# A change to a kernel

A Trainium2 kernel in raw Bass. Each change is traced through the code before it is run; then its result is given, and at the end why.

## The inputs

From the reference program:

~~~python
kernel_name = 'mk_decoder_postln_d1_seqx_r4_4a61b1'
~~~

The reference program's inputs, by name, type and shape:

~~~text
x: float32 [8, 112, 1024]
ctx_4096: float32 [8, 375, 1024]
L0_attn_Wq: float32 [1024, 1024]
L0_attn_Wk: float32 [1024, 1024]
L0_attn_Wv: float32 [1024, 1024]
L0_attn_Wo: float32 [1024, 1024]
L0_ffn_weight: float32 [1024, 1024]
L0_ffn_bias: float32 [1024]
L0_ffn_lora_A: float32 [3, 16, 1024]
L0_ffn_lora_B: float32 [3, 1024, 16]
L0_ffn_lora_start_indices: int32 [4]
~~~

## The kernel

This version passes the check below. Parts that the changes do not touch are left out, as marked.

~~~python
from contextlib import ExitStack
import numpy as np
import concourse.bass as bass
from concourse import mybir
F32 = mybir.dt.float32
F32R = mybir.dt.float32r
I32 = mybir.dt.int32
ALU = mybir.AluOpType
ACT = mybir.ActivationFunctionType
AX = mybir.AxisListType
P = 128
B = 8
S = 112
D = 1024
KT = D // P
HD = 64
PAIRS = D // (2 * HD)
HB = B // 2
HT = HB * S
LK = 375
LKP = LK + 1
CR = 125
CC = LK // CR
R = 16
NA = 3
RA = NA * R
BIAS_ROW = RA
SECOND = 64
EPS = 1e-5
MASKED = -2e9
WARM_UP = 6
SCORE_SCALE = 1.0 / (2.0 * HD ** 0.5)
TILES = B * S // P
HALF = D // 2
CJ = 4
CK = KT // CJ
NB = 8
A0, X0, W0, S0, F0 = 0, 57344, 114688, 155648, 192000
# ... lines 39 to 43 left out
WO = 2 * TILES
FIRST_HALF = 0
TURNS = ["a0", "a1", "a2", "b0", "b1", "a3", "b2", "a4", "a5", "b3", "a6", "b4", "b5", "b6", "b7"]
AT_TURN = {name: q for q, name in enumerate(TURNS)}
LOW = ["A0", "A1"]
def any_yet(n):
# ... lines 50 to 55 stand in the diff
    return slice(i * P, i * P + P)
def segments(i):
    t, out = i * P, []
    while t < i * P + P:
        b, s = divmod(t, S)
# ... lines 61 to 64 left out
def build(nc, x_feat, x_tok, qkv_w, wo_w, ffn_w, ctx_feat, ctx_tok, starts, rotary, causal,
          identity, route, out):
    st = ExitStack()
    with st:
        def at(name, shape, where, dt=F32):
            return nc.alloc_sbuf_tensor_at(name, shape, dt, offset=BASE + where)
        def sem(name):
            return st.enter_context(nc.semaphore(name))
        x1_rows = nc.dram_tensor("x1_rows", [B * S, D], F32, kind="Internal").ap()
# ... lines 74 to 84 left out
        qk = [[at(f"{n}{i}", [P, B, S], S0 + 7168 * i + 3584 * m)
               for m, n in enumerate(("q_feat", "k_feat"))] for i in range(2)]
        v_feat = at("v_feat", [P, B, S], S0 + 14336)
        v_tok = at("v_tok", [S, B, P], S0 + 17920)
        prob = [at(f"prob{i}", [S, HB, S], S0 + 22016 + 1792 * i) for i in range(4)]
# ... lines 90 to 108 stand in the diff
            size = 4
            for n in shape[1:]:
                size *= n
            spot[0] += -size % 32 + size
            return at(name, shape, spot[0] - (-size % 32 + size), dt)
        cprob_t = small("cprob_t", [CR, CC, S])
        ident = small("ident", [P, P])
# ... lines 116 to 121 left out
        sel = small("sel", [RA, B])
# ... lines 123 to 127 left out
        stats = small("stats", [P, 5, 2, 6])
        norm = [small("norm1", [P, TILES, 6]), small("norm2", [S, B, 6]), small("norm3", [P, TILES, 6])]
        ctop = small("ctop", [S, B, 4])
        assert spot[0] <= 212800, spot
        bank = [st.enter_context(nc.psum_tensor(f"bank{i}", [P, 512], F32)) for i in range(8)]
        PROD = bank[0:2]
        TURN = bank[2:4]
        SCORE = bank[4:6]
        HEADS = bank[6]
        GROUP = [bank[0], bank[7], bank[1]] + [bank[g % 2] for g in range(2 * WO - 3)]
        MIX = [bank[5], bank[7]]
        CSCORE = bank[4]
        CTURN = bank[6]
        const_in, warm_set = sem("const_in"), sem("warm_set")
# ... lines 142 to 154 left out
        heads_done, heads_rounded = sem("heads_done"), sem("heads_rounded")
        heads_rest = sem("heads_rest")
        routed, power_set = sem("routed"), sem("power_set")
        wo_in = [sem(f"wo_in{q}") for q in range(2 * NB)]
        wo_rounded, wo_rest = sem("wo_rounded"), sem("wo_rest")
        x_t_in = [sem(f"x_t_in{i}") for i in range(4)]
        group_done, wo_added, wo_stats = sem("group_done"), sem("wo_added"), sem("wo_stats")
        aggr = [sem(f"aggr{n}") for n in range(3)]
        var_set = [sem(f"var_set{n}") for n in range(3)]
# ... lines 164 to 191 stand in the diff
        @block.sync
        def _(sp):
# ... lines 194 to 204 left out
            for s in range(2, PAIRS):
                for w in range(2):
                    sp.wait_ge(w_mixed, 2 * (s - 2) + w + 1)
                    sp.dma_start(w_raw[w][:, :, :], qkv_w[s, w]).then_inc(w_in[w], 16)
                sp.wait_ge(w_rest, 3 * (s - 2) + 3)
# ... lines 210 to 338 stand in the diff
            i = TILES - 1
            for n in range(2):
                sp.wait_ge(last_ready[1 - n], 1)
                cols = slice(HALF * (1 - n), HALF * (1 - n) + HALF)
                sp.dma_start(out_rows[tile_of(i), cols], y_t[i % 3][:, cols]).then_inc(y_out[i % 3], 16)
# ... lines 344 to 347 left out
        def _(pe):
            def project_part(k, w, h, to):
                for a, b in ((w_hi[w], x_hi), (w_hi[w], x_lo), (w_lo[w], x_hi)):
                    last = pe.matmul(to[:, 0:HT], a[:, k, :], b[:, k, HT * h:HT * h + HT],
# ... lines 352 to 400 left out
            def step(s, u):
# ... lines 402 to 429 left out
                project(2, 1, PROD[1])
                pe.wait_ge(prob_t_kept, 4 * p + 3)
# ... lines 432 to 438 stand in the diff
                    pe.wait_ge(w0_rest[w], 1)
                pe.wait_ge(x_rest, k + 1)
                for h in range(2):
                    last = project_part(k, w, h, (PROD, SCORE)[w][h])
                    if k == KT - 1:
                        last.then_inc(proj_done, 1)
# ... lines 445 to 506 left out
            def wo(i, n):
                g = group_of(i, n, 0)
                wait_bank(g)
                pe.wait_ge(wo_rest, NB * (n + 1))
                for k in range(KT):
                    last = part(0, i, n, k, GROUP[g])
                last.then_inc(group_done, 1)
# ... lines 514 to 527 stand in the diff
                pe.wait_ge(x1_ready, i + 1)
                if q:
                    pe.wait_ge(turn_rest, 2 * q)
                for c in range(2):
                    for k in range(4):
                        f = (4 * c + k) * P
                        last = pe.transpose(TURN[c][:, k * P:k * P + P], x_t[i % 4][:, f:f + P],
                                            ident[:, :])
                    last.then_inc(turned, 1)
            def turn_row(b):
                q = AT_TURN[f"b{b}"]
                pe.wait_ge(x2_ready, b + 1)
                pe.wait_ge(turn_rest, 2 * q)
                for c in range(2):
                    for k in range(4):
                        f = (4 * c + k) * P
                        last = pe.transpose(TURN[c][:, k * S:k * S + S], row[b % 2][:, f:f + P],
                                            ident[0:S, 0:S])
                    last.then_inc(turned, 1)
            def cross_score(b):
                pe.wait_ge(turn_rest, 2 * AT_TURN[f"a{min(b, TILES - 1)}"] + 2)
                if b:
                    pe.wait_ge(cexped, b)
                for j in range(CJ):
                    pe.wait_ge(cf_rest, CJ * b + j + 1)
                    for k in range(CK * j, CK * j + CK):
                        for a, c in ((act_hi, cf_hi), (act_hi, cf_lo), (act_lo, cf_hi)):
                            last = pe.matmul(CSCORE[0:S, 0:LKP], a[:, k, tokens_of(b)], c[:, k, :],
# ... lines 556 to 568 left out
            def cross_mix(b):
# ... lines 570 to 574 left out
                for c in range(CC):
                    pe.wait_ge(ct_in[c], 32 * (b + 1))
                    for n in range(2):
                        last = pe.matmul(MIX[n][0:S, :], cprob_t[:, c, :],
                                         ct[c][:, HALF * n:HALF * n + HALF],
                                         start=(c == 0), stop=(c == CC - 1))
# ... lines 581 to 587 stand in the diff
                    pe.wait_ge(t_added, c)
                to = CTURN
                for k in range(KT):
# ... lines 591 to 595 left out
                    if k > 0:
                        last = pe.matmul(to[:, 0:2 * S], a_both[:, k, :], act_hi[:, k, cols],
# ... lines 598 to 682 left out
        def _(act):
# ... lines 684 to 754 left out
            act.activation(w_hi[2][:, :, :], w_raw[2][:, :, :], ACT.Copy).then_inc(w0_rounded[2], 1)
# ... lines 756 to 760 left out
            for s in range(1, PAIRS - 1):
                step(s)
            def round_wo(q):
                n, at_q = divmod(q, NB)
# ... lines 765 to 772 stand in the diff
            exponentials(p, 0)
# ... lines 774 to 793 left out
            for q in range(NB, NB + 4):
                round_wo(q)
            round_heads(s, 1)
            for q in range(NB + 4, 2 * NB):
# ... lines 798 to 809 stand in the diff
                act.activation(x_t[i % 4][:, :], x_t[i % 4][:, :], ACT.Identity,
                               bias=norm[0][:, i, 5:6], scale=norm[0][:, i, 4:5]).then_inc(x1_ready, 1)
            def norm_x2(b):
                act.wait_ge(shift_set[1], b + 1)
                act.activation(row[b % 2][:, :], row[b % 2][:, :], ACT.Identity,
                               bias=norm[1][:, b, 5:6], scale=norm[1][:, b, 4:5]).then_inc(x2_ready, 1)
            def round_turned(name):
                q, i = AT_TURN[name], int(name[1:])
                cols, w = (tile_of(i), P) if name[0] == "a" else (tokens_of(i), S)
                for c in range(2):
                    act.wait_ge(turned, 2 * q + c + 1)
                    act.activation(act_hi[:, 4 * c:4 * c + 4, cols],
                                   TURN[c][:, 0:4 * w].rearrange("p (k s) -> p k s", k=4),
                                   ACT.Copy).then_inc(turn_rounded, 1)
            def cross_exp(b):
                act.wait_ge(cshifted, b + 1)
                if b:
                    act.wait_ge(cturned, b)
                act.activation(cprob[:, 0:LK], CSCORE[0:S, 0:LK], ACT.Exp,
                               bias=ctop[:, b, 1:2], accum_out=ctop[:, b, 2:3]).then_inc(cexped, 1)
            def keep_cprob_t(b):
                act.wait_ge(cturned, b + 1)
                if b:
                    act.wait_ge(ct_used, CC * b)
# ... lines 834 to 856 stand in the diff
                act.wait_ge(group_done, f + 1)
# ... lines 858 to 865 stand in the diff
                act.wait_ge(shift_set[2], i + 1)
                act.activation(y_t[i % 3][:, :], y_t[i % 3][:, :], ACT.Identity,
                               bias=norm[2][:, i, 5:6], scale=norm[2][:, i, 4:5]).then_inc(y_ready, 1)
            for m in range(4):
                round_cf(m)
# ... lines 871 to 969 stand in the diff
            norm_y(0)
            round_turned("b7")
# ... lines 972 to 981 left out
            norm_y(TILES - 2)
            i = TILES - 1
            act.wait_ge(shift_set[2], i + 1)
            act.activation(y_t[i % 3][:, 0:HALF], y_t[i % 3][:, 0:HALF], ACT.Identity,
# ... lines 986 to 992 stand in the diff
            dve.tensor_tensor(mix[:, :, 0, :], raw[:, :, 0, :], raw[:, :, 1, :], ALU.add)
            dve.tensor_tensor(mix[:, :, 1, :], raw[:, :, 0, :], raw[:, :, 1, :],
                              ALU.subtract).then_inc(w0_mixed[0], 1)
            dve.wait_ge(w0_rounded[0], 1)
            dve.tensor_tensor(w_lo[0][:, :, :], w_mix0[:, :, :],
                              w_hi[0][:, :, :].bitcast(F32), ALU.subtract).then_inc(w0_rest[0], 1)
            for k in range(KT):
                dve.wait_ge(x_rounded, k + 1)
                dve.tensor_tensor(x_lo[:, k, :], x_raw[:, k, :], x_hi[:, k, :].bitcast(F32),
                                  ALU.subtract).then_inc(x_rest, 1)
# ... lines 1003 to 1102 left out
            def add_wo(g):
                i, n = GROUPS[g]
                cols, slot = slice(HALF * n, HALF * n + HALF), i % 4
                if n == 0:
                    dve.wait_ge(x_t_in[slot], 32 if i < 4 else 64)
                dve.wait_ge(group_done, g + 1)
                dve.tensor_tensor(x_t[slot][:, cols], GROUP[g][:, :], x_t[slot][:, cols],
                                  ALU.add).then_inc(wo_added, 1)
                dve.wait_ge(wo_added, g + 1)
                dve.bn_stats(stats[:, slot, n, :], x_t[slot][:, cols]).then_inc(wo_stats, 1)
                if n == 1:
                    dve.wait_ge(wo_stats, g + 1)
                    dve.bn_aggr(norm[0][:, i, 0:2], stats[:, slot, :, :]).then_inc(aggr[0], 1)
                    centre(0, i, P)
            def rest_turned(name):
                q, i = AT_TURN[name], int(name[1:])
                cols, w = (tile_of(i), P) if name[0] == "a" else (tokens_of(i), S)
                for c in range(2):
                    ks = slice(4 * c, 4 * c + 4)
                    dve.wait_ge(turn_rounded, 2 * q + c + 1)
                    dve.tensor_tensor(act_lo[:, ks, cols],
                                      TURN[c][:, 0:4 * w].rearrange("p (k s) -> p k s", k=4),
                                      act_hi[:, ks, cols].bitcast(F32),
                                      ALU.subtract).then_inc(turn_rest, 1)
            def cross_top(b):
                dve.wait_ge(cscored, CJ * b + CJ)
# ... lines 1129 to 1131 left out
                dve.tensor_scalar(ctop[:, b, 1:2], ctop[:, b, 0:1], -1.0, None,
                                  ALU.mult).then_inc(cshifted, 1)
# ... lines 1134 to 1140 stand in the diff
                    cols = slice(HALF * n, HALF * n + HALF)
                    dve.scalar_tensor_tensor(out=row[b % 2][:, cols], in0=MIX[n][0:S, :],
                                             scalar=ctop[:, b, 3:4], in1=row[b % 2][:, cols],
                                             op0=ALU.mult, op1=ALU.add).then_inc(cadded, 1)
                for n in range(2):
                    cols = slice(HALF * n, HALF * n + HALF)
                    dve.wait_ge(cadded, 2 * b + n + 1)
                    dve.bn_stats(stats[0:S, 4, n, :], row[b % 2][:, cols]).then_inc(cstats, 1)
                dve.wait_ge(cstats, 2 * b + 2)
# ... lines 1150 to 1164 stand in the diff
                    dve.wait_ge(group_done, f + 1)
                    src = GROUP[f][:, :]
                else:
                    dve.wait_ge(y_kept, f - WO + 1)
                    src = y_t[i % 3][:, HALF * n:HALF * n + HALF]
                dve.bn_stats(stats[:, i % 3, n, :], src).then_inc(y_stats, 1)
                if n == 1:
# ... lines 1172 to 1178 stand in the diff
            rest_turned("a1")
            cross_top(0)
            add_wo(7)
            rest_turned("a2")
# ... lines 1183 to 1192 left out
            rest_turned("a3")
            add_wo(11)
# ... lines 1195 to 1206 stand in the diff
            add_wo(13)
# ... lines 1208 to 1239 left out
        def _(pool):
# ... lines 1241 to 1267 left out
            for s in range(1, PAIRS):
                prepare_w(s)
# ... lines 1270 to 1282 stand in the diff
                v = norm[which][0:width, i, :]
                pool.wait_ge(var_set[which], 2 * i + 2)
                pool.tensor_tensor(v[:, 4:5], v[:, 2:3], minus_half[0:width, :],
                                   ALU.pow).then_inc(rstd_set[which], 1)
                pool.wait_ge(rstd_set[which], i + 1)
# ... lines 1288 to 1371 stand in the diff
def constants():
# ... lines 1373 to 1420 left out
~~~

## The check

Each version is built for the chip and then run in the instruction-level simulator with its race detector on. The run must end, and the outputs must be finite and agree with the reference within bounds. A version can fail by a data race, a semaphore race, a deadlock, NaN or inf, wrong values, a read of memory that it has not written, or a refusal by the build. The simulator fills memory that was never written with NaN and refuses most reads of bytes that still belong to an earlier tile.

## Change 1, to the kernel above

~~~diff
--- before.py
+++ after.py
@@ -50,6 +50,16 @@
     return n > 0
 def group_of(i, n, ffn):
     return next(g for g in range(WO * ffn, WO * ffn + WO) if GROUPS[g] == (i, n))
+def pieces(b):
+    t, out = b * S, []
+    while t < b * S + S:
+        i, r = divmod(t, P)
+        n = min(P - r, b * S + S - t)
+        out.append((i, r, t - b * S, n))
+        t += n
+    return out
+def rows_in(b):
+    return 16 * sum(len(pieces(c)) for c in range(b % 2, b + 1, 2))
 def tokens_of(b):
     return slice(b * S, b * S + S)
 def tile_of(i):
@@ -90,19 +100,23 @@
         prob_t = [at(f"prob_t{i}", [S, HB, S], S0 + 29184 + 1792 * i) for i in range(4)]
         half_w = [[at(f"wo{n}", [P, NB, 2, HALF], where, F32R) for n, where in enumerate((W0, X0))],
                   [at(f"ffn{n}", [P, NB, 2, HALF], where, F32R) for n, where in enumerate((W0, X0))]]
-        wo_raw = ([at(f"wo_raw{q}", [P, 4, P], F0 + 2048 * q) for q in range(NB)]
-                  + [at(f"wo_raw{NB + q}", [P, 4, P], X0 + 32768 + 2048 * q) for q in range(NB)])
+        wo_raw = [at(f"wo_raw{q}", [P, HALF], F0 + 2048 * q) for q in range(NB)]
+        half_raw = [at(f"half_raw{n}", [P, NB, 2, HALF], where) for n, where in enumerate((W0, X0))]
         cf_hi = at("cf_hi", [P, KT, LKP], X0 + 32768, F32R)
         cf_lo = at("cf_lo", [P, KT, LKP], X0 + 32768 + 12032, F32R)
-        cf_raw = [at(f"cf_raw{i}", [P, CK, LKP], W0 + 32768 + 3008 * i) for i in range(2)]
+        cf_raw = at("cf_raw", [P, KT, LKP], X0 + 32768 + 12032)
         ct = [at(f"ctx_tok{c}", [CR, D], S0 + 4096 * c) for c in range(CC)]
         row = [at(f"row{i}", [S, D], S0 + 12288 + 4096 * i) for i in range(2)]
-        ff_raw = [at(f"ff_raw{i}", [P, 4, P], S0 + 20480 + 2048 * i) for i in range(3)]
-        a_both = at("a_both", [P, KT, P], S0 + 26624, F32R)
-        cprob = at("cprob", [S, LKP], S0 + 30720)
-        b_low = at("b_low", [P, KT, P], S0 + 32224)
+        a_both = at("a_both", [P, KT, P], S0 + 20480, F32R)
+        a_raw = at("a_raw", [P, KT, P], S0 + 20480)
+        cprob = at("cprob", [S, LKP], S0 + 24576)
+        t_sum = at("t_sum", [RA, 2 * S], S0 + 26080)
+        b_hi = at("b_hi", [P, KT, P], W0 + 32768, F32R)
+        b_lo = at("b_lo", [P, KT, P], W0 + 36864, F32R)
+        b_raw = at("b_raw", [P, KT, P], W0 + 36864)
         x_t = [at(f"x_t{i}", [P, D], F0 + 4096 * i) for i in range(4)]
-        t_low = at("t_low", [P, B * S], F0 + 12288)
+        t_both = at("t_both", [P, B * S], S0 + 27008, F32R)
+        warm = at("warm", [P, HT], F0 + 12288)
         y_t = [at(f"y_t{i}", [P, D], F0 + 4096 * i) for i in range(3)]
         spot = [F0 + 16384]
         def small(name, shape, dt=F32):
@@ -164,28 +178,26 @@
         rstd_set = [sem(f"rstd_set{n}") for n in range(3)]
         shift_set = [sem(f"shift_set{n}") for n in range(3)]
         x1_ready = sem("x1_ready")
-        x1_stored = [sem(f"x1_stored{i}") for i in range(4)]
         row_in = [sem(f"row_in{i}") for i in range(2)]
         turned, turn_rounded, turn_rest = sem("turned"), sem("turn_rounded"), sem("turn_rest")
-        cf_in = [sem(f"cf_in{i}") for i in range(2)]
+        cf_in = [sem(f"cf_in{j}") for j in range(CJ)]
         cf_rounded, cf_rest = sem("cf_rounded"), sem("cf_rest")
         ct_in, ct_used = [sem(f"ct_in{c}") for c in range(CC)], sem("ct_used")
         cscored, ctopped, cshifted = sem("cscored"), sem("ctopped"), sem("cshifted")
         cexped, cinverted, cturned = sem("cexped"), sem("cinverted"), sem("cturned")
         cprob_t_kept, cadded, cstats = sem("cprob_t_kept"), sem("cadded"), sem("cstats")
         x2_ready = sem("x2_ready")
-        ff_in = [sem(f"ff_in{i}") for i in range(3)]
+        ff_in = [sem(f"ff_in{u}") for u in range(2 * NB)]
+        a_in, a_rounded, a_rest = sem("a_in"), sem("a_rounded"), sem("a_rest")
         ff_added, ff_rounded, ff_rest = sem("ff_added"), sem("ff_rounded"), sem("ff_rest")
-        b_low_in, low_set = sem("b_low_in"), sem("low_set")
-        t_done, t_part_kept, t_added, t_masked = (sem("t_done"), sem("t_part_kept"),
-                                                  sem("t_added"), sem("t_masked"))
+        b_in, b_rounded, b_rest, low_set = sem("b_in"), sem("b_rounded"), sem("b_rest"), sem("low_set")
+        t_done, t_part_kept, t_added = sem("t_done"), sem("t_part_kept"), sem("t_added")
+        t_rounded, t_rest = sem("t_rounded"), sem("t_rest")
         y_kept, y_stats, y_ready = sem("y_kept"), sem("y_stats"), sem("y_ready")
         last_ready = [sem(f"last_ready{n}") for n in range(2)]
         y_out = [sem(f"y_out{i}") for i in range(3)]
         block = st.enter_context(nc.Block())
         last_s, last_p = PAIRS - 1, PAIRS - 2
-        A_BLOCKS = (8, 9)
-        BLOCKS = [(0, q) for q in range(NB)] + [(2, h) for h in range(2)] + [(1, q) for q in range(NB)]
         def weight(of, n, k, part):
             q, kk = 4 * (k // 4), k % 4
             return half_w[of][n][:, q:q + 4, part, kk * P:kk * P + P]
@@ -210,129 +222,99 @@
                 sp.dma_start(w_raw[2][:, :, :], qkv_w[s, 2]).then_inc(w_in[2], 16)
             def load_wo(n, q):
                 kh, j = divmod(q, 4)
-                sp.dma_start(wo_raw[NB * n + q][:, :, :],
+                to = wo_raw[q][:, :] if n == 0 else half_raw[1][:, q, 1, :]
+                sp.dma_start(to.rearrange("p (k c) -> p k c", k=4),
                              wo_w[4 * n + j, :, 4 * kh:4 * kh + 4, :]).then_inc(wo_in[NB * n + q], 16)
             def load_x(i):
                 if i >= 4:
-                    sp.wait_ge(x1_stored[i - 4], 16)
                     sp.wait_ge(turned, 2 * AT_TURN[f"a{i - 4}"] + 2)
+                    for b in (i - 4, i - 3):
+                        sp.wait_ge(row_in[b % 2], rows_in(b))
                 for b, s, r, n in segments(i):
                     sp.dma_start(x_t[i % 4][r:r + n, :],
                                  x_tok[s:s + n, b, :, :].rearrange("s k f -> s (k f)")
                                  ).then_inc(x_t_in[i % 4], 16)
             def load_cf(m):
                 b, j = divmod(m, CJ)
-                if m >= 2:
-                    sp.wait_ge(cf_rest, m - 1)
-                sp.dma_start(cf_raw[m % 2][:, :, :],
+                if b:
+                    sp.wait_ge(cscored, CJ * (b - 1) + j + 1)
+                sp.dma_start(cf_raw[:, CK * j:CK * j + CK, :],
                              ctx_feat[b, j // 2, :, CK * (j % 2):CK * (j % 2) + CK, :]
-                             ).then_inc(cf_in[m % 2], 16)
+                             ).then_inc(cf_in[j], 16)
             def load_ct(b):
                 for c in range(CC):
                     if b:
                         sp.wait_ge(ct_used, CC * (b - 1) + c + 1)
                     sp.dma_start(ct[c][0:S, :], ctx_tok[b, 0:S, c, :]).then_inc(ct_in[c], 16)
                     sp.dma_start(ct[c][S:CR, :], ctx_tok[b, S:CR, c, :]).then_inc(ct_in[c], 16)
-            def store_x1(i):
-                sp.wait_ge(x1_ready, i + 1)
-                sp.dma_start(x1_rows[tile_of(i), :], x_t[i % 4][:, :]).then_inc(x1_stored[i % 4], 16)
-            def load_row(b):
-                for i in sorted({(b * S) // P, (b * S + S - 1) // P}):
-                    sp.wait_ge(x1_stored[i % 4], 16 * (i // 4 + 1))
+            def copy_row(b):
                 if b >= 2:
                     sp.wait_ge(turned, 2 * AT_TURN[f"b{b - 2}"] + 2)
-                sp.dma_start(row[b % 2][:, :], x1_rows[tokens_of(b), :]).then_inc(row_in[b % 2], 16)
+                for i, r, s, n in pieces(b):
+                    sp.wait_ge(x1_ready, i + 1)
+                    sp.dma_start(row[b % 2][s:s + n, :], x_t[i % 4][r:r + n, :]
+                                 ).then_inc(row_in[b % 2], 16)
             def load_ff(u):
-                if u >= 3:
-                    sp.wait_ge(ff_rest, u - 2)
-                n, q = BLOCKS[u]
-                if n == 2:
-                    src = ffn_w[0, :, 4 * q:4 * q + 4, :]
-                else:
-                    kh, j = divmod(q, 4)
-                    src = ffn_w[1 + 4 * n + j, :, 4 * kh:4 * kh + 4, :]
-                sp.dma_start(ff_raw[u % 3][:, :, :], src).then_inc(ff_in[u % 3], 16)
+                n, q = divmod(u, NB)
+                kh, j = divmod(q, 4)
+                sp.wait_ge(group_done, group_of(TILES - 1, n, 0) + 1)
+                sp.dma_start(half_raw[n][:, q, 1, :].rearrange("p (k c) -> p k c", k=4),
+                             ffn_w[1 + 4 * n + j, :, 4 * kh:4 * kh + 4, :]).then_inc(ff_in[u], 16)
             for q in range(NB):
                 load_wo(0, q)
             sp.wait_ge(proj_done, 6 * PAIRS)
             for q in range(NB):
                 load_wo(1, q)
-            load_cf(0)
-            load_cf(1)
+            for m in range(4):
+                load_cf(m)
             for i in range(4):
                 sp.wait_ge(wo_rest, 2 * i + 2)
                 load_x(i)
             sp.wait_ge(heads_done, 2 * PAIRS)
             load_ct(0)
-            for u in range(3):
-                load_ff(u)
-            sp.dma_start(b_low[0:SECOND, :, :],
-                         ffn_w[1:KT + 1, 0:SECOND, KT, :].rearrange("j p c -> p j c")
-                         ).then_inc(b_low_in, 16)
-            for m in range(2, 6):
+            sp.dma_start(a_raw[:, :, :], ffn_w[0, :, 0:KT, :]).then_inc(a_in, 16)
+            sp.dma_start(b_raw[:, :, :], ffn_w[1:KT + 1, :, KT, :].rearrange("j p c -> p j c")
+                         ).then_inc(b_in, 16)
+            copy_row(0)
+            copy_row(1)
+            for m in range(4, 8):
                 load_cf(m)
-            store_x1(0)
-            load_row(0)
-            store_x1(1)
             load_x(4)
-            store_x1(2)
-            load_row(1)
-            load_x(5)
-            load_cf(6)
-            load_cf(7)
-            load_x(6)
+            copy_row(2)
             for m in range(8, 12):
                 load_cf(m)
             load_ct(1)
+            load_x(5)
             for m in range(12, 16):
                 load_cf(m)
-            load_row(2)
             load_ct(2)
-            load_cf(16)
-            load_cf(17)
-            load_ff(3)
-            load_ff(4)
-            load_ff(5)
-            store_x1(3)
-            load_row(3)
+            load_x(6)
+            copy_row(3)
+            for u in range(4):
+                load_ff(u)
+            for m in range(16, 20):
+                load_cf(m)
             load_ct(3)
-            load_ff(6)
-            load_ff(7)
-            load_ff(8)
-            load_cf(18)
-            load_cf(19)
-            load_cf(20)
-            load_cf(21)
-            store_x1(4)
-            load_row(4)
+            for u in range(4, 8):
+                load_ff(u)
+            copy_row(4)
+            for m in range(20, 24):
+                load_cf(m)
             load_ct(4)
-            load_ff(9)
-            load_ff(10)
-            store_x1(5)
-            load_cf(22)
-            load_cf(23)
-            load_cf(24)
-            load_cf(25)
-            load_row(5)
+            copy_row(5)
+            for m in range(24, 28):
+                load_cf(m)
             load_ct(5)
-            store_x1(6)
-            load_ff(11)
-            load_ff(12)
-            load_cf(26)
-            load_cf(27)
-            load_cf(28)
-            load_cf(29)
-            load_row(6)
+            for u in range(8, 12):
+                load_ff(u)
+            copy_row(6)
+            for m in range(28, 32):
+                load_cf(m)
             load_ct(6)
-            load_ff(13)
-            load_ff(14)
-            load_ff(15)
-            load_cf(30)
-            load_cf(31)
-            load_ff(16)
-            load_row(7)
+            for u in range(12, 16):
+                load_ff(u)
+            copy_row(7)
             load_ct(7)
-            load_ff(17)
             for i in range(TILES - 1):
                 sp.wait_ge(y_ready, i + 1)
                 sp.dma_start(out_rows[tile_of(i), :], y_t[i % 3][:, :]).then_inc(y_out[i % 3], 16)
@@ -432,7 +414,7 @@
                 turn_v(s, 0)
             pe.wait_ge(warm_set, 1)
             for _ in range(WARM_UP):
-                pe.matmul(bank[7][:, 0:HT], t_low[:, 0:P], t_low[:, 0:HT], start=True, stop=True)
+                pe.matmul(bank[7][:, 0:HT], warm[:, 0:P], warm[:, :], start=True, stop=True)
             for k, w in ([(k, 0) for k in range(4)] + [(k, 1) for k in range(4)]
                          + [(k, w) for k in range(4, KT) for w in range(2)]):
                 if k == 0:
@@ -514,14 +496,15 @@
             def ffn(i, n):
                 g = group_of(i, n, 1)
                 wait_bank(g)
-                pe.wait_ge(ff_rest, NB + (NB + 2) * n)
+                pe.wait_ge(ff_rest, NB + NB * n)
                 pe.wait_ge(turn_rest, 2 * AT_TURN[f"b{i + 1}"] + 2)
                 for k in range(KT):
                     part(1, i, n, k, GROUP[g], ends=False)
-                pe.wait_ge(b_low_in, 16)
-                pe.wait_ge(low_set, 3)
-                pe.wait_ge(t_masked, (i * P + P - 1) // (2 * S) + 1)
-                pe.matmul(GROUP[g][:, :], t_low[:, tile_of(i)], b_low[:, 4 * n:4 * n + 4, :],
+                pe.wait_ge(b_rest, 1)
+                pe.wait_ge(t_rest, 2 * ((i * P + P - 1) // (2 * S)) + 2)
+                pe.matmul(GROUP[g][:, :], t_both[:, tile_of(i)], b_hi[:, 4 * n:4 * n + 4, :],
+                          start=False, stop=False)
+                pe.matmul(GROUP[g][:, :], t_both[:, tile_of(i)], b_lo[:, 4 * n:4 * n + 4, :],
                           start=False, stop=True).then_inc(group_done, 1)
             def turn_tile(i):
                 q = AT_TURN[f"a{i}"]
@@ -581,7 +564,7 @@
                     last.then_inc(ct_used, 1)
             def low_rank(c, turns):
                 cols = slice(2 * c * S, 2 * c * S + 2 * S)
-                pe.wait_ge(ff_rest, NB + 2)
+                pe.wait_ge(a_rest, 1)
                 pe.wait_ge(turn_rest, 2 * AT_TURN[f"b{2 * c + 1}"] + 2)
                 pe.wait_ge(cprob_t_kept, turns)
                 if c:
@@ -765,8 +748,8 @@
                 act.wait_ge(wo_in[q], 16)
                 act.wait_ge(proj_done, 6 * PAIRS - 2 + (0, 0, 0, 1, 1, 1, 2, 2)[at_q] if n == 0
                             else 6 * PAIRS)
-                act.activation(half_w[0][n][:, at_q, 0, :], wo_raw[q][:, :, :],
-                               ACT.Copy).then_inc(wo_rounded, 1)
+                src = wo_raw[q][:, :] if n == 0 else half_raw[1][:, at_q, 1, :]
+                act.activation(half_w[0][n][:, at_q, 0, :], src, ACT.Copy).then_inc(wo_rounded, 1)
             s, p = last_s, last_p
             round_w(s, 2)
             keep_v_tok(p, 1)
@@ -798,12 +781,8 @@
                 round_wo(q)
             def round_cf(m):
                 b, j = divmod(m, CJ)
-                act.wait_ge(cf_in[m % 2], 16 * (m // 2) + 16)
-                if b:
-                    act.wait_ge(cscored, CJ * (b - 1) + j + 1)
-                else:
-                    act.wait_ge(wo_rest, 2 * NB)
-                act.activation(cf_hi[:, CK * j:CK * j + CK, :], cf_raw[m % 2][:, :, :],
+                act.wait_ge(cf_in[j], 16 * b + 16)
+                act.activation(cf_hi[:, CK * j:CK * j + CK, :], cf_raw[:, CK * j:CK * j + CK, :],
                                ACT.Copy).then_inc(cf_rounded, 1)
             def norm_x1(i):
                 act.wait_ge(shift_set[0], i + 1)
@@ -834,23 +813,24 @@
                 act.activation(cprob_t[:, :, :], CTURN[0:CR, 0:CC * S],
                                ACT.Copy).then_inc(cprob_t_kept, 1)
             def round_ff(u):
-                n, q = BLOCKS[u]
-                if n == 2:
-                    act.wait_ge(ff_in[u % 3], 16 * (u // 3) + 16)
-                    to = a_both[:, 4 * q:4 * q + 4, :]
+                n, q = divmod(u, NB)
+                if q // 4 == n:
+                    act.wait_ge(ff_added, 4 * n + q % 4 + 1)
                 else:
-                    if q // 4 == n:
-                        act.wait_ge(ff_added, 4 * n + q % 4 + 1)
-                    else:
-                        act.wait_ge(ff_in[u % 3], 16 * (u // 3) + 16)
-                    act.wait_ge(group_done, group_of(TILES - 1, n, 0) + 1)
-                    to = half_w[1][n][:, q, 0, :]
-                act.activation(to, ff_raw[u % 3][:, :, :], ACT.Copy).then_inc(ff_rounded, 1)
+                    act.wait_ge(ff_in[u], 16)
+                act.activation(half_w[1][n][:, q, 0, :], half_raw[n][:, q, 1, :],
+                               ACT.Copy).then_inc(ff_rounded, 1)
+            def round_low():
+                act.wait_ge(a_in, 16)
+                act.activation(a_both[:, :, 0:SECOND], a_raw[:, :, 0:SECOND],
+                               ACT.Copy).then_inc(a_rounded, 1)
+                act.wait_ge(b_in, 16)
+                act.activation(b_hi[:, :, :], b_raw[:, :, :], ACT.Copy).then_inc(b_rounded, 1)
             def keep_t_part(c):
-                cols = slice(2 * c * S, 2 * c * S + 2 * S)
                 act.wait_ge(t_done, c + 1)
-                act.wait_ge(low_set, 3)
-                act.activation(t_low[0:RA, cols], CTURN[SECOND:SECOND + RA, 0:2 * S],
+                if c:
+                    act.wait_ge(t_rest, 2 * c)
+                act.activation(t_sum[:, :], CTURN[SECOND:SECOND + RA, 0:2 * S],
                                ACT.Copy).then_inc(t_part_kept, 1)
             def keep_y(i, n):
                 f = group_of(i, n, 1)
@@ -858,8 +838,9 @@
                 if n == 0 and i >= 3:
                     act.wait_ge(y_out[i % 3], 16 * (i // 3))
                 elif n == 0:
-                    act.wait_ge(x1_stored[i], 32)
                     act.wait_ge(turned, 2 * AT_TURN[f"a{i + 4}"] + 2)
+                    for b in (i + 4, i + 5):
+                        act.wait_ge(row_in[b % 2], rows_in(b))
                 act.activation(y_t[i % 3][:, HALF * n:HALF * n + HALF], GROUP[f][:, :],
                                ACT.Copy).then_inc(y_kept, 1)
             def norm_y(i):
@@ -871,99 +852,94 @@
             norm_x1(0)
             norm_x1(1)
             round_turned("a0")
+            round_low()
             norm_x1(2)
             round_turned("a1")
+            cross_exp(0)
             round_cf(4)
             round_cf(5)
-            cross_exp(0)
+            keep_cprob_t(0)
+            round_turned("a2")
             round_cf(6)
             round_cf(7)
-            keep_cprob_t(0)
-            round_turned("a2")
+            cross_exp(1)
             round_cf(8)
             round_cf(9)
-            cross_exp(1)
+            keep_cprob_t(1)
+            norm_x2(0)
             round_cf(10)
             round_cf(11)
-            norm_x2(0)
-            keep_cprob_t(1)
+            cross_exp(2)
+            round_turned("b0")
             round_cf(12)
             round_cf(13)
-            cross_exp(2)
-            round_turned("b0")
+            keep_cprob_t(2)
+            norm_x2(1)
             round_cf(14)
             round_cf(15)
-            keep_cprob_t(2)
-            norm_x2(1)
-            round_ff(0)
-            round_ff(1)
-            round_ff(2)
             round_turned("b1")
             norm_x1(3)
             round_turned("a3")
-            round_ff(3)
-            round_ff(4)
-            round_ff(5)
             norm_x2(2)
+            for u in range(4):
+                round_ff(u)
+            cross_exp(3)
+            round_turned("b2")
             round_cf(16)
             round_cf(17)
-            cross_exp(3)
-            round_turned("b2")
             norm_x1(4)
+            keep_cprob_t(3)
+            round_turned("a4")
             round_cf(18)
             round_cf(19)
-            keep_cprob_t(3)
-            round_turned("a4")
-            round_ff(6)
-            round_ff(7)
-            norm_x1(5)
+            cross_exp(4)
+            norm_x2(3)
             round_cf(20)
             round_cf(21)
-            cross_exp(4)
-            norm_x2(3)
-            round_cf(22)
-            round_cf(23)
+            norm_x1(5)
             keep_cprob_t(4)
             round_turned("a5")
             round_turned("b3")
-            round_ff(8)
-            round_ff(9)
+            for u in range(4, 8):
+                round_ff(u)
+            round_cf(22)
+            round_cf(23)
             norm_x1(6)
+            cross_exp(5)
+            norm_x2(4)
             round_cf(24)
             round_cf(25)
-            cross_exp(5)
-            norm_x2(4)
-            round_cf(26)
-            round_cf(27)
             keep_t_part(0)
-            round_ff(10)
-            round_ff(11)
             keep_y(0, 0)
             keep_cprob_t(5)
             round_turned("a6")
             round_turned("b4")
-            round_ff(12)
+            round_cf(26)
+            round_cf(27)
+            round_ff(8)
+            round_ff(9)
+            cross_exp(6)
+            norm_x2(5)
             round_cf(28)
             round_cf(29)
-            cross_exp(6)
-            norm_x2(5)
-            round_cf(30)
-            round_cf(31)
             keep_t_part(1)
-            round_ff(13)
+            round_ff(10)
+            round_ff(11)
             keep_y(1, 0)
             keep_cprob_t(6)
             round_turned("b5")
-            round_ff(14)
-            round_ff(15)
-            round_ff(16)
+            round_cf(30)
+            round_cf(31)
             cross_exp(7)
             norm_x2(6)
             keep_t_part(2)
+            round_ff(12)
+            round_ff(13)
             keep_y(2, 0)
             keep_cprob_t(7)
             round_turned("b6")
-            round_ff(17)
+            round_ff(14)
+            round_ff(15)
             norm_x2(7)
             keep_y(0, 1)
             keep_y(1, 1)
@@ -986,7 +962,7 @@
                            bias=norm[2][:, i, 5:6], scale=norm[2][:, i, 4:5]).then_inc(last_ready[0], 1)
         @block.vector
         def _(dve):
-            dve.memset(t_low[:, 0:HT], 1.0).then_inc(warm_set, 1)
+            dve.memset(warm[:, :], 1.0).then_inc(warm_set, 1)
             dve.wait_ge(w_in[0], 16)
             raw = w_raw[0][:, :, :].rearrange("p k (h t i) -> p (k h) t i", h=2, t=2)
             mix = w_mix0[:, :, :].rearrange("p k (h t i) -> p (k h) t i", h=2, t=2)
@@ -1134,7 +1110,7 @@
             def add_row(b):
                 dve.wait_ge(cexped, b + 1)
                 dve.reciprocal(ctop[:, b, 3:4], ctop[:, b, 2:3]).then_inc(cinverted, 1)
-                dve.wait_ge(row_in[b % 2], 16 * (b // 2) + 16)
+                dve.wait_ge(row_in[b % 2], rows_in(b))
                 dve.wait_ge(ct_used, CC * b + CC)
                 dve.wait_ge(cinverted, b + 1)
                 for n in range(2):
@@ -1150,15 +1126,24 @@
                 dve.bn_aggr(norm[1][:, b, 0:2], stats[0:S, 4, :, :]).then_inc(aggr[1], 1)
                 centre(1, b, S)
             def mask_t(c):
-                cols = slice(2 * c * S, 2 * c * S + 2 * S)
                 dve.wait_ge(t_part_kept, c + 1)
-                dve.tensor_tensor(t_low[0:RA, cols], CTURN[0:RA, 0:2 * S], t_low[0:RA, cols],
+                dve.tensor_tensor(t_sum[:, :], CTURN[0:RA, 0:2 * S], t_sum[:, :],
                                   ALU.add).then_inc(t_added, 1)
+                dve.wait_ge(low_set, 2)
                 dve.wait_ge(t_added, c + 1)
-                dve.tensor_tensor(t_low[0:RA, cols].rearrange("p (b s) -> p b s", b=2),
-                                  t_low[0:RA, cols].rearrange("p (b s) -> p b s", b=2),
-                                  sel[:, 2 * c:2 * c + 2].unsqueeze(2).broadcast_to([RA, 2, S]),
-                                  ALU.mult).then_inc(t_masked, 1)
+                for h in range(2):
+                    cols = tokens_of(2 * c + h)
+                    dve.tensor_scalar(t_both[0:RA, cols], t_sum[:, h * S:h * S + S],
+                                      sel[:, 2 * c + h:2 * c + h + 1], None,
+                                      ALU.mult).then_inc(t_rounded, 1)
+                for h in range(2):
+                    cols = tokens_of(2 * c + h)
+                    dve.wait_ge(t_rounded, 2 * c + h + 1)
+                    dve.scalar_tensor_tensor(out=t_both[SECOND:SECOND + RA, cols],
+                                             in0=t_sum[:, h * S:h * S + S],
+                                             scalar=sel[:, 2 * c + h:2 * c + h + 1],
+                                             in1=t_both[0:RA, cols].bitcast(F32),
+                                             op0=ALU.mult, op1=ALU.subtract).then_inc(t_rest, 1)
             def measure_y(i, n):
                 f = group_of(i, n, 1)
                 if i == TILES - 1 and n == 1:
@@ -1172,7 +1157,12 @@
                     dve.wait_ge(y_stats, f - WO + 1)
                     dve.bn_aggr(norm[2][:, i, 0:2], stats[:, i % 3, :, :]).then_inc(aggr[2], 1)
                     centre(2, i, P)
-            for g in range(6):
+            for g in range(3):
+                add_wo(g)
+            dve.wait_ge(heads_done, 2 * PAIRS)
+            dve.memset(t_both[32:SECOND, :].bitcast(F32), 1.0).then_inc(low_set, 1)
+            dve.memset(t_both[SECOND:P, :].bitcast(F32), 0.0).then_inc(low_set, 1)
+            for g in range(3, 6):
                 add_wo(g)
             rest_turned("a0")
             add_wo(6)
@@ -1195,12 +1185,6 @@
             cross_top(3)
             rest_turned("b2")
             add_wo(12)
-            dve.wait_ge(x1_stored[3], 16)
-            dve.wait_ge(turned, 2 * AT_TURN["a3"] + 2)
-            dve.memset(t_low[32:SECOND, :], 1.0).then_inc(low_set, 1)
-            dve.memset(t_low[SECOND:P, :], 0.0).then_inc(low_set, 1)
-            dve.wait_ge(heads_done, 2 * PAIRS)
-            dve.memset(b_low[SECOND:P, :, :], 0.0).then_inc(low_set, 1)
             rest_turned("a4")
             add_row(3)
             cross_top(4)
@@ -1270,13 +1254,14 @@
             def rest_wo(q):
                 n, at_q = divmod(q, NB)
                 pool.wait_ge(wo_rounded, q + 1)
-                pool.tensor_tensor(half_w[0][n][:, at_q, 1, :], wo_raw[q][:, :, :],
+                src = wo_raw[q][:, :] if n == 0 else half_raw[1][:, at_q, 1, :]
+                pool.tensor_tensor(half_w[0][n][:, at_q, 1, :], src,
                                    half_w[0][n][:, at_q, 0, :].bitcast(F32),
                                    ALU.subtract).then_inc(wo_rest, 1)
             def rest_cf(m):
                 j = m % CJ
                 pool.wait_ge(cf_rounded, m + 1)
-                pool.tensor_tensor(cf_lo[:, CK * j:CK * j + CK, :], cf_raw[m % 2][:, :, :],
+                pool.tensor_tensor(cf_lo[:, CK * j:CK * j + CK, :], cf_raw[:, CK * j:CK * j + CK, :],
                                    cf_hi[:, CK * j:CK * j + CK, :].bitcast(F32),
                                    ALU.subtract).then_inc(cf_rest, 1)
             def power(which, i, width):
@@ -1288,84 +1273,82 @@
                 pool.tensor_tensor(v[:, 5:6], v[:, 3:4], v[:, 4:5],
                                    ALU.mult).then_inc(shift_set[which], 1)
             def add_one(u):
-                n, q = BLOCKS[u]
-                pool.wait_ge(ff_in[u % 3], 16 * (u // 3) + 16)
-                pool.tensor_tensor(ff_raw[u % 3][:, q % 4, :], ff_raw[u % 3][:, q % 4, :], ident[:, :],
-                                   ALU.add).then_inc(ff_added, 1)
+                n, q = divmod(u, NB)
+                block = half_raw[n][:, q, 1, P * (q % 4):P * (q % 4) + P]
+                pool.wait_ge(ff_in[u], 16)
+                pool.tensor_tensor(block, block, ident[:, :], ALU.add).then_inc(ff_added, 1)
             def rest_ff(u):
-                n, q = BLOCKS[u]
+                n, q = divmod(u, NB)
                 pool.wait_ge(ff_rounded, u + 1)
-                if n == 2:
-                    ks = slice(4 * q, 4 * q + 4)
-                    pool.tensor_tensor(a_both[:, ks, SECOND:P], ff_raw[u % 3][:, :, SECOND:P],
-                                       a_both[:, ks, SECOND:P].bitcast(F32),
-                                       ALU.subtract).then_inc(ff_rest, 1)
-                else:
-                    pool.tensor_tensor(half_w[1][n][:, q, 1, :], ff_raw[u % 3][:, :, :],
-                                       half_w[1][n][:, q, 0, :].bitcast(F32),
-                                       ALU.subtract).then_inc(ff_rest, 1)
+                pool.tensor_tensor(half_w[1][n][:, q, 1, :], half_raw[n][:, q, 1, :],
+                                   half_w[1][n][:, q, 0, :].bitcast(F32),
+                                   ALU.subtract).then_inc(ff_rest, 1)
+            def rest_low():
+                pool.wait_ge(a_rounded, 1)
+                pool.tensor_tensor(a_both[:, :, SECOND:P], a_raw[:, :, SECOND:P],
+                                   a_both[:, :, 0:SECOND].bitcast(F32),
+                                   ALU.subtract).then_inc(a_rest, 1)
+                pool.wait_ge(b_rounded, 1)
+                pool.tensor_tensor(b_lo[:, :, :], b_raw[:, :, :], b_hi[:, :, :].bitcast(F32),
+                                   ALU.subtract).then_inc(b_rest, 1)
             pool.wait_ge(power_set, 1)
             for q in range(2 * NB):
                 rest_wo(q)
-            for m in range(4):
+            rest_cf(0)
+            rest_cf(1)
+            power(0, 0, P)
+            rest_cf(2)
+            rest_cf(3)
+            power(0, 1, P)
+            rest_low()
+            power(0, 2, P)
+            for m in range(4, 8):
                 rest_cf(m)
-            for i in range(3):
-                power(0, i, P)
-            add_one(0)
-            add_one(1)
-            add_one(2)
-            for m in range(4, 12):
-                rest_cf(m)
+            rest_cf(8)
+            rest_cf(9)
             power(1, 0, S)
-            for m in range(12, 16):
+            for m in range(10, 14):
                 rest_cf(m)
             power(1, 1, S)
-            rest_ff(0)
-            rest_ff(1)
-            rest_ff(2)
+            rest_cf(14)
+            rest_cf(15)
             power(0, 3, P)
-            add_one(3)
-            rest_ff(3)
-            rest_ff(4)
-            rest_ff(5)
             power(1, 2, S)
+            for u in range(4):
+                add_one(u)
+            for u in range(4):
+                rest_ff(u)
             rest_cf(16)
+            rest_cf(17)
             power(0, 4, P)
-            for m in range(17, 20):
-                rest_cf(m)
-            rest_ff(6)
-            rest_ff(7)
+            rest_cf(18)
+            rest_cf(19)
+            power(1, 3, S)
+            rest_cf(20)
+            rest_cf(21)
             power(0, 5, P)
-            rest_cf(20)
-            power(1, 3, S)
-            for m in range(21, 24):
+            for u in range(4, 8):
+                rest_ff(u)
+            rest_cf(22)
+            rest_cf(23)
+            power(0, 6, P)
+            power(1, 4, S)
+            for m in range(24, 28):
                 rest_cf(m)
             rest_ff(8)
             rest_ff(9)
-            power(0, 6, P)
-            rest_cf(24)
-            rest_cf(25)
-            power(1, 4, S)
-            rest_cf(26)
-            rest_cf(27)
+            power(1, 5, S)
+            rest_cf(28)
+            rest_cf(29)
             rest_ff(10)
             rest_ff(11)
-            rest_ff(12)
-            rest_cf(28)
-            rest_cf(29)
-            power(1, 5, S)
             rest_cf(30)
             rest_cf(31)
-            rest_ff(13)
-            add_one(14)
-            rest_ff(14)
-            add_one(15)
-            rest_ff(15)
-            add_one(16)
-            rest_ff(16)
             power(1, 6, S)
-            add_one(17)
-            rest_ff(17)
+            for u in range(12, 16):
+                add_one(u)
+            for u in range(12, 16):
+                rest_ff(u)
             power(1, 7, S)
             for i in range(TILES):
                 power(2, i, P)
~~~

### Trace

1. The hunks, in order.
- Helpers: `pieces(b)` and `rows_in(b)` are new.
- Allocation: `wo_raw` is cut to 8. New are `half_raw`, one `cf_raw`, `a_raw`, `t_sum`, `b_hi`, `b_lo`, `b_raw`, `t_both` and `warm`. `ff_raw`, `b_low` and `t_low` go.
- Semaphores: `x1_stored`, `b_low_in` and `t_masked` go; `cf_in` becomes 4, `ff_in` 16; `a_*`, `b_*`, `t_rounded` and `t_rest` appear.
- SP: x1 no longer goes through DRAM. `copy_row` copies `x_t` to `row`. `load_x`, `load_cf` and `load_ff` get new waits, and the queue is reordered.
- PE: warm-up operand, two low-rank-add matmuls in `ffn`, and a wait in `low_rank`.
- Activation: `round_wo`, `round_cf`, `round_ff`, `round_low`, `keep_t_part`, `keep_y`, and the order.
- Vector: `add_row` wait, `mask_t`, memsets moved.
- Pool: sources, `rest_low`, and the order.

2. `pieces` by hand, S=112 and P=128. Row 0 covers tokens 0–111, one piece in tile 0. Row 1 covers 112–223, pieces in tiles 0 and 1. Row 2 covers 224–335, tiles 1 and 2. Row 3 covers 336–447, tiles 2 and 3. Rows 4, 5 and 6 have two pieces each; row 7 (784–895) has one, in tile 6. So `rows_in(0)`=16, `rows_in(1)`=32, `rows_in(2)`=16*(1+2)=48, `rows_in(3)`=16*(2+2)=64.

3. Are the new placements disjoint where they live together? From S0: `a_both` 20480–24576, `cprob` 24576–26080, `t_sum` 26080–26976, `t_both` 27008–30592. `row[1]` ends at 20480. `b_hi` is W0+32768–36864 and `b_lo` W0+36864–40960, which ends exactly at S0 (114688+40960=155648). `cf_lo` ends at X0+56832, below W0. Of what lives with it, `half_raw` shares bytes only with the half-weights it becomes. No overlap.

4. Does `t_both` land on `prob[3]` (S0+27392) or `prob_t[0]` (S0+29184) while still in use? The memsets follow `dve.wait_ge(heads_done, 2 * PAIRS)`. `a_raw` and `b_raw` are loaded by SP after the same wait. Closed for the readers of prob_t on PE.

5. `cf_raw` shares its bytes with `cf_lo`. `load_cf` for b≥1 waits `cscored, CJ*(b-1)+j+1`, so PE has read both halves of chunk j. `round_cf` then waits `cf_in[j]` at 16*b+16, implying the same thing for `cf_hi`. One DMA is in flight per `cf_in[j]`. Closed. For b=0 the loads follow `proj_done, 6 * PAIRS`, so the x tiles beneath are finished with by PE.

6. Low-rank path: `round_low` copies columns 0:64 in place, and `rest_low` waits `a_rounded` before it writes 64:128. `b_lo` is written over `b_raw` after `b_rounded`. `mask_t(c)` increments `t_rounded` twice and `t_rest` twice; `ffn` waits for `2*((i*P+127)//224)+2`: i=0 gives 2, i=3 gives 2*(511//224)+2=6, i=6 gives 8. Pair 3 ends at 8. Partitions 48–63 hold the memset 1.0 and 112–127 hold 0.0. The counts agree.

7. Now the SP queue with `load_x`. For i≥4 it waits for `row_in[b % 2]` at `rows_in(b)` for b = i-4 and i-3. The row pairs are right: tile 0 is needed by rows 0 and 1, tile 1 by 1 and 2, tile 2 by 2 and 3. The question is whether each such copy has been issued earlier on the same queue.
- `load_x(4)`: rows 0, 1. `copy_row(0)` and `copy_row(1)` are earlier. `row_in[0]` reaches 16, `row_in[1]` reaches 32. Met.
- `load_x(5)`: rows 1, 2. `copy_row(2)` comes straight after `load_x(4)`. Its `x1_ready` needs are 2 and 3, and its `turned` wait is for b0, none of which needs tile 5. `row_in[0]` reaches 48. Met.
- `load_x(6)`: rows 2, 3. The printed order is `load_ct(2)`, `load_x(6)`, `copy_row(3)`. The wait on `row_in[1]` is for `rows_in(3)`=64.

8. Who can raise `row_in[1]` to 64? The only increment of `row_in` in the changed code is in `copy_row`. Before `load_x(6)` only `copy_row(1)` has an odd b, with two pieces, so the semaphore stands at 32. The missing 32 come from `copy_row(3)`, behind the blocked wait in program order of the same sequencer. Per the Trainium skill's DMA page, semaphore waits happen on the issuing sequencer before dispatch, so the later copy cannot be issued past the wait. The wait is never met.

9. Could another engine still finish without SP? Vector's `add_row(3)` waits for `row_in[1]` at 64 as well, and Activation's `norm_x1(6)` needs tile 6. `load_ff` and `load_cf(16)` onward are also behind the stuck wait, so `round_ff(0)` waits for `ff_in[0]`. Everything stalls; the kernel cannot end.

10. Is SP certain to get that far? Before it stand `load_cf(8..15)`, `load_ct(1)` and `load_ct(2)`. They need `cscored` for b up to 2 and `ct_used` for b up to 1. Activation runs `round_cf(4)`–`round_cf(15)` interleaved with `cross_exp(0..2)`. Pool's `rest_cf(4..15)` needs powers for x1 tiles 0–2 and rows 0, 1 only. Either SP reaches `load_x(6)` and stops there, or it stops sooner; both are hangs.

11. Could a race come first? `load_x(4)` overwrites slot 0 after `turned` for a0 and both row copies land. `copy_row(b)` for b≥2 waits for `turned` of row b-2, after the row was read. `keep_y(0,0)` waits for rows 4 and 5, the right rows for tile 4, but is not reached. A row semaphore with two DMAs is only waited on at the full total of its row, as the warning about shared DMA semaphores asks. No earlier race shows.

12. Build legality: the new matmuls use F32R on both sides, with PSUM output 512 wide. `scalar_tensor_tensor` reads partitions 0–47 from both SBUF inputs and writes 64–111; its inputs start in one quadrant. DMAs stay in SBUF or DRAM. Nothing here is plainly refused, though the F32 memset into bytes later read as F32R is not settled by the printed lines; the Trainium skill does not say.

13. Weighing: the self-blocking wait in `load_x(6)` is independent of timing and certain on every schedule. Possible build doubts in step 12 are weak. The forecast is a deadlock on the SP queue, with `row_in[1]` at 32 against 64.

Verdict before the run: it deadlocks (chance of passing: 3 in 100).

### Result

The version deadlocked.

~~~text
DeadlockException: Deadlock detected!
simulate(): machine quiescent with 54 timeline(s) still parked — deadlock:
  core 0 I-254: parked on SemWait { wait: SyncWait { sync_type: semaphore, id: 185, ant_name: Some("turned"), wait_mode: sem_ge_imm, wait_value: Some(8), wait_reg: None }, receive_overhead_ns: 0 }
  core 0 I-2665: parked on SemWait { wait: SyncWait { sync_type: semaphore, id: 193, ant_name: Some("cf_rest"), wait_mode: sem_ge_imm, wait_value: Some(9), wait_reg: None }, receive_overhead_ns: 29 }
~~~

## Trying a fix

The message, cut to two of 54 timelines, parks one on `turned` at 8 and one on `cf_rest` at 9. Eight is 2*3+2: `copy_row(2)` waits for b0. Nine is `cross_score(2)` on PE, which needs `load_cf(8)`, queued behind `copy_row(2)`; PE likely turns b0 only after that score. The moved `copy_row(2)` line closes the ring. Behind it `load_x(6)` waits for `row_in[1]` at 64, ahead of its own `copy_row(3)`. Sorting the queue may not suffice: tiles 5 and 6 would then wait for rows 0 and 1 to be turned, while Vector likely wants those tiles sooner. The repair tried here frees slots 1 and 2 without a free row slot. Only the leftovers for rows 2 and 3 pass through `x1_rows`; other copies stay direct, and `copy_row(2)` follows `load_cf(15)`.

~~~diff
--- before.py
+++ after.py
@@ -179,4 +179,5 @@
         shift_set = [sem(f"shift_set{n}") for n in range(3)]
         x1_ready = sem("x1_ready")
+        x1_stored = sem("x1_stored")
         row_in = [sem(f"row_in{i}") for i in range(2)]
         turned, turn_rounded, turn_rest = sem("turned"), sem("turn_rounded"), sem("turn_rest")
@@ -229,6 +230,9 @@
                 if i >= 4:
                     sp.wait_ge(turned, 2 * AT_TURN[f"a{i - 4}"] + 2)
-                    for b in (i - 4, i - 3):
-                        sp.wait_ge(row_in[b % 2], rows_in(b))
+                    if i > 4:
+                        sp.wait_ge(x1_stored, 32)
+                    else:
+                        for b in range(2):
+                            sp.wait_ge(row_in[b], rows_in(b))
                 for b, s, r, n in segments(i):
                     sp.dma_start(x_t[i % 4][r:r + n, :],
@@ -253,6 +257,9 @@
                 for i, r, s, n in pieces(b):
                     sp.wait_ge(x1_ready, i + 1)
-                    sp.dma_start(row[b % 2][s:s + n, :], x_t[i % 4][r:r + n, :]
-                                 ).then_inc(row_in[b % 2], 16)
+                    if b in (2, 3) and i < 3:
+                        src = x1_rows[i * P + r:i * P + r + n, :]
+                    else:
+                        src = x_t[i % 4][r:r + n, :]
+                    sp.dma_start(row[b % 2][s:s + n, :], src).then_inc(row_in[b % 2], 16)
             def load_ff(u):
                 n, q = divmod(u, NB)
@@ -281,13 +288,16 @@
                 load_cf(m)
             load_x(4)
-            copy_row(2)
+            for i in (1, 2):
+                sp.wait_ge(x1_ready, i + 1)
+                sp.dma_start(x1_rows[tile_of(i), :], x_t[i][:, :]).then_inc(x1_stored, 16)
+            load_x(5)
+            load_x(6)
             for m in range(8, 12):
                 load_cf(m)
             load_ct(1)
-            load_x(5)
             for m in range(12, 16):
                 load_cf(m)
+            copy_row(2)
             load_ct(2)
-            load_x(6)
             copy_row(3)
             for u in range(4):
~~~

Chunks 8 to 15 no longer sit behind b0, and tiles 5 and 6 wait only for a1, a2 and both stores, 32 in all. Row 1 has left slot 1 by `load_x(4)`, and the `rows_in` totals are unchanged. One semaphore is added; `turned` has id 185, and the names declared after it leave room below 256. The left-out orders of PE and Vector remain the main risk, since the rest of the change has never run past this deadlock. Chance of passing: 62 in 100.

The patched version passed the check.

The pass confirms that the patched order ends; the patched version was not run on a chip. The patch cures both faults, but rows 2 and 3 lose three direct copies, and `load_x(5)` waits also for tile 2's store. "PE likely turns b0 only after that score" and "Vector likely wants those tiles sooner" guess at left-out lines. The first is not needed: printed Activation has `round_cf(8)` before `norm_x2(0)`. The detour through `x1_rows` was not tested against sorting alone.

## Why change 1 failed

The ring closes on printed lines, without a guess at PE's order. With two loads `cf_in[0]` stands at 32 against the 48 that `round_cf(8)` needs. Activation runs that before `norm_x2(0)`, so `x2_ready` stays 0 and `turn_row(0)` cannot run. SP therefore never leaves `copy_row(2)`, and the chunk that Activation waits for is never loaded.

The deciding rule is from the code: each queue is blocked behind its own wait. The Trainium skill's DMA page agrees that waits sit on the issuing sequencer. Before the change `load_row(2)` had the same wait for row 0's turn, but stood after `load_cf(15)`.

The hidden fault follows the same rule: a count that only a later instruction of the same queue can supply is never met. A chip would hang too (not run), since both waits are in the program itself.

The trace in hindsight. The outcome was reached by a wrong cause. Step 7 decided it: it is right that no wait of `copy_row(2)` needs tile 5, but it goes on to "`row_in[0]` reaches 48. Met.", which is false. It did not follow the wait for b0 through the other engines.

Step 9, "`round_ff(0)` waits for `ff_in[0]`": by the code it waits for `ff_added` at 1, and it is Pool's `add_one(0)` that waits for `ff_in[0]`. Activation also stops earlier, at `round_cf(8)`.

Step 10 lists what SP must pass before `load_x(6)` and leaves out `copy_row(2)` with its wait for `turned`. Its fallback, that SP might stop sooner, is what happened.

Step 13, "with `row_in[1]` at 32 against 64": SP stops before that wait.

The `load_x(6)` fault of steps 7 and 8 is real by the code but was not reached. The patched version lacks it: there `load_x(6)` waits for `x1_stored` at 32, and both stores precede it in the queue. The build doubt of step 12 is settled for the check: the build went through.

To carry over. When an instruction with a wait is added to an in-order queue or moved in it, expand the wait into the full chain on the other engines, and check that nothing this chain needs stands behind that wait. Do this in queue order, before accepting a later blocked wait as the first.
